# A change to a kernel

A Trainium2 kernel in raw Bass. Each change is traced through the code before it is run; then its result is given, and at the end why.

## The inputs

From the reference program:

~~~python
kernel_name = 'mk_audio_tower_d1_tok_audfeat768_r4_da238d'
~~~

The reference program's inputs, by name, type and shape:

~~~text
x: float32 [64, 256, 192]
L0_tok_W_w: float32 [192, 192]
L0_tok_W_b: float32 [192]
L0_tok_b: float32 [192]
L0_tok_V_w: float32 [1, 192]
L0_tok_V_b: float32 [1]
L0_tok_P_w: float32 [192, 192]
L0_tok_P_b: float32 [192]
L0_attn_basis_w: float32 [64, 192]
L0_attn_core: float32 [64, 64]
L0_attn_head_residual: float32 [12, 64, 64]
L0_attn_value_w: float32 [192, 192]
L0_attn_value_b: float32 [192]
L0_ffn_gate_weight: float32 [8, 192]
L0_ffn_gate_bias: float32 [8]
L0_ffn_w1: float32 [8, 128, 192]
L0_ffn_w2: float32 [8, 192, 128]
L0_ffn_w3: float32 [8, 128, 192]
L0_ffn_sw1: float32 [128, 192]
L0_ffn_sw2: float32 [192, 128]
L0_ffn_sw3: float32 [128, 192]
~~~

## The kernel

This version passes the check below. Parts that the changes do not touch are left out, as marked.

~~~python
import numpy as np
import concourse.bass as bass
from concourse import mybir
from contextlib import ExitStack
F32 = mybir.dt.float32
F16 = mybir.dt.float16
I32 = mybir.dt.int32
ALU = mybir.AluOpType
ACT = mybir.ActivationFunctionType
AX = mybir.AxisListType
B, S, D = 64, 256, 192
PL, STRIDE = 4, 2
P = (S - PL) // STRIDE + 1
NH, R = 12, 64
HD = D // NH
HV = HD + 1
U = 4
NU = NH // U
UW = U * P
NP = NH // 2
QW = NP * P
E, TOPK, G = 8, 2, 4
I = 128
NE = E + 1
CUT = D + 1 - 128
SHIFT = 2.0 ** 15
TB = 4
NG = B // TB
LAST = B + 14
KT = D // 2
LAG = 4
RING = 3
HEADS_MADE, ATTN_SPLIT, HEADS_SPLIT = 0, 2, 3
W1_MAX, W3_MAX, W2_MAX, FFN_MAX, FFN_SCALES = 1, 2, 3, 4, 5
HI_SPLITS = {6: ("w2",), 7: (("w1", 0),), 8: (("w1", 1), ("w1", 2)), 9: (("w3", 0),),
             10: (("w3", 1),), 11: (("w3", 2),)}
LO_SPLITS = {7: "w2", 8: ("w1", 0), 9: ("w1", 1), 10: ("w3", 0), 11: ("w3", 1)}
def on(n):
    return 0 <= n < B
def upto(n):
    return min(n, B - 1) + 1
def is_number(it, which):
    return isinstance(it, int) and it == which
def walk(step):
    for it in range(LAST):
        step(it)
def windows(x):
    return bass.AP(tensor=x.tensor, offset=0, ap=[[S * D, B], [STRIDE * D, P + 1], [1, PL * D]])
def audio_tower(nc, x, x_t, w_tok, b_tok, v_tok, vb_tok, p_tok, attn_w, attn_vb, core, head_res,
                gate_w, gate_b, w1, w3, w2, eye, out):
    with ExitStack() as ctx:
        def sb(name, shape, dt=F32):
            return ctx.enter_context(nc.sbuf_tensor(name, shape, dt))
        def bank(name, n=1):
            return ctx.enter_context(nc.psum_tensor(name, [128, n * 512], F32))
        def sem(name):
            return ctx.enter_context(nc.semaphore(name))
# ... lines 58 to 62 left out
        gate_bias = sb("gate_bias", [128, E])
        eye_s = sb("eye_s", [128, 128])
        eye16 = sb("eye16", [128, 128], F16)
        AW = 128 + D
# ... lines 67 to 83 left out
        NSC = 7
# ... lines 85 to 97 left out
        dot = sb("dot", [128, 2, D])
        score = sb("score", [128, 2, PL])
        win_top = sb("win_top", [P, 2, 1])
        win_e = sb("win_e", [P, 2, PL])
# ... lines 102 to 120 left out
        lat_d = sb("lat_d", [128, 2, 2 * P], F16)
        q_pair = sb("q_pair", [128, 2, QW], F16)
        q_lows = sb("q_lows", [128, 2, QW], F16)
        vals = sb("vals", [P, 2, NH, HV])
        q_a = sb("q_a", [128, RING, NH * P], F16)
        attn_raw = q_a[:].rearrange("p a n -> p (a n)").bitcast(F32)[:, 0:3 * AW].rearrange("p (a n) -> p a n", a=3)
        q_b = sb("q_b", [128, RING, NH * P], F16)
        row_max = sb("row_max", [P, 2, NH])
        max_hl = sb("max_hl", [P, 2, 128], F16)
        max_hlT = sb("max_hlT", [2 * NH, 2, P], F16)
        probs = stage[0:P, 0:4 * UW].rearrange("p (a n) -> p a n", a=4)
        ctxT = stage[:, 4 * UW:4 * UW + 2 * NU * P].rearrange("p (a n) -> p a n", a=2)
        recip = sb("recip", [P, NH])
        logits = sb("logits", [P, B, E])
        late = z2T_flat[:].bitcast(F32)
        FW = 3 * NE * I
        end = B * 3 * P // 2
        w1_raw, w3_raw = (late[:, end - m * FW:end - (m - 1) * FW].rearrange("p (a n) -> p a n", a=3) for m in (1, 2))
        w2_raw = late[:, end - 2 * FW - NE * D:end - 2 * FW].rearrange("p (e d) -> p e d", e=NE)
        ffn = {"w1": (W1, w1_raw, w1_hi, w1_lo), "w3": (W3, w3_raw, w3_hi, w3_lo)}
        choice = logits
        GW = TB * P
        over_a, over_b = (q[:].rearrange("p a n -> p (a n)") for q in (q_a, q_b))
        silu = over_a[:, 0:4 * GW].bitcast(F32).rearrange("p (a n) -> p a n", a=2)
        inner = over_b[:, 0:4 * GW].bitcast(F32).rearrange("p (a n) -> p a n", a=2)
        inner_hi = over_a[:, 4 * GW:6 * GW].rearrange("p (a n) -> p a n", a=2)
        inner_lo = over_b[:, 4 * GW:6 * GW].rearrange("p (a n) -> p a n", a=2)
        zd = q_pair[:].rearrange("p a n -> p (a n)").rearrange("p (r n) -> p r n", r=3)
        HALF = GW // 2
        sizes = (("sig", E), ("biased", E), ("masked", E), ("rank", E), ("cmp", E),
                 ("group", G), ("group_rank", G), ("group_cmp", G), ("norm", 1))
        room, at = {}, 0
        for name, width in sizes:
            room[name] = stage[0:P, at:at + B * width].rearrange("p (b e) -> p b e", e=width)
            at += B * width
        sig, biased, masked, rank, comp = (room[n] for n in ("sig", "biased", "masked", "rank", "cmp"))
        group, group_rank, group_cmp, norm = (room[n] for n in ("group", "group_rank", "group_cmp", "norm"))
        tok_bank, pool_bank, lat_bank, turn_bank = (bank(n) for n in ("tok_b", "pool_b", "lat_b_", "turn_b"))
        q_bank, max_bank, s_bank, ctx_bank = (bank(n) for n in ("q_bank", "max_b", "s_bank", "ctx_b"))
        banks = [tok_bank, pool_bank, lat_bank, s_bank, q_bank, max_bank, ctx_bank, turn_bank]
        att_ps = turn_bank[0:P, 0:NU * 128].rearrange("p (h d) -> p h d", d=32)
        lat16 = lat_bank[:, :].bitcast(F16)
        turn16 = turn_bank[:, :].bitcast(F16)
        s = {n: sem(n) for n in (
            "tok_params", "attn_params", "head_params", "w1_params", "w3_params", "w2_params",
            "amax_part", "amax_done", "prep", "consts", "tok_ready", "attn_ready", "heads_ready", "ffn_scaled",
            "ffn_hi", "ffn_lo", "zd_in0", "zd_in1", "zd_in2",
            "xT_in0", "xT_in1", "wins_in0", "wins_in1", "shifted0", "shifted1",
            "max_rows0", "max_rows1", "max_rows2", "spread0", "spread1", "spread2",
            "tok_psum", "pooledT_psum", "h_psum", "z1T_psum", "lat_psum",
            "val_psum", "q_psum", "max_psum", "s_psum", "ctx_psum", "maxT_psum", "att_psum",
            "z2T_psum", "logit_psum",
            "tanh_done", "win_exp", "pooledT_copied", "h_copied", "xn1", "z1T_copied", "lat_hi", "q_hi",
            "exp_done", "maxT_copied", "ctxT_copied", "xn2", "z2_hi", "z2T_copied",
            "score_done", "win_max_done", "win_z_done", "win_r_done", "stats1", "mv1", "lat_lo", "val_done",
            "q_lo", "max_done", "max_hi", "max_hl_done", "recip_done", "att_done", "res_done", "stats2", "mv2",
            "logits_copied",
            "prod_done", "half_done", "pooled_done", "vpe_done", "rstd_done", "shift1", "shift2",
            "z1_hi", "z1_done", "z2_done", "lat_copied",
            "gate_tanh", "gate_step", "ranks_started", "h1_psum", "h3_psum", "silu_done", "inner_done",
            "inner_hi_done", "inner_lo_done", "y_psum", "acc_done", "last_acc", "stored",
        )}
        block = ctx.enter_context(nc.Block())
        @block.sync
        def _(sp):
            for dst, src in ((w_tok_s[:], w_tok), (b_tok_s[96:128, :], b_tok), (v_tok_s[:], v_tok),
                             (vb_s[:], vb_tok), (p_tok_s[:], p_tok), (eye_s[:], eye)):
                sp.dma_start(dst, src).then_inc(s["tok_params"], 16)
            for dst, src in ((attn_raw, attn_w), (value_b[:], attn_vb), (gate_raw[:], gate_w),
                             (gate_bias[:], gate_b)):
                sp.dma_start(dst, src).then_inc(s["attn_params"], 16)
            sp.dma_start(head_raw, head_res).then_inc(s["head_params"], 16)
            sp.dma_start(core_raw, core).then_inc(s["head_params"], 16)
            def load_tokens(n):
                if on(n):
                    if n >= 2:
                        sp.wait_ge(s["tok_psum"], n - 1)
                    sp.dma_start(xT[0:KT, n % 2, :, :],
                                 x_t[n, :, :].rearrange("(t p) q -> p t q", t=2)
                                 ).then_inc(s[f"xT_in{n % 2}"], 16)
            def load_frames(n):
                if on(n):
                    if n >= 2:
                        sp.wait_ge(s["half_done"], n - 1)
                    sp.dma_start(wins[:, n % 2, :, :].rearrange("p l d -> p (l d)"),
                                 windows(x)[n, :, :]).then_inc(s[f"wins_in{n % 2}"], 16)
            def shift_scores(n):
                if on(n):
                    sp.wait_ge(s["score_done"], n + 1)
                    sp.dma_start(score[0:P, n % 2, 2:4], score[1:128, n % 2, 0:2]).then_inc(s[f"shifted{n % 2}"], 16)
            def spread_hi(n):
                if on(n):
                    sp.wait_ge(s["q_hi"], NU * (n + 1))
                    for r in (0, R):
                        for c in (0, 1):
                            sp.dma_start(q_a[r:r + R, n % RING, c * QW:(c + 1) * QW],
                                         q_pair[c * R:(c + 1) * R, n % 2, :]).then_inc(s[f"spread{n % RING}"], 16)
            def spread_lo(n):
                if on(n):
                    sp.wait_ge(s["q_lo"], NU * (n + 1))
                    for c in (0, 1):
                        sp.dma_start(q_b[0:R, n % RING, c * QW:(c + 1) * QW],
                                     q_lows[c * R:(c + 1) * R, n % 2, :]).then_inc(s[f"spread{n % RING}"], 16)
            def spread_max(n):
                if on(n):
                    sp.wait_ge(s["maxT_copied"], n + 1)
                    sp.dma_start(q_b[R:R + 2, n % RING, :].rearrange("r (h n) -> r h n", h=NH),
                                 max_hlT[:, n % 2, :]).then_inc(s[f"max_rows{n % RING}"], 16)
            def step(it):
                spread_lo(it - 12)
                spread_max(it - 12)
                load_frames(it - 6)
                load_tokens(it - 2)
                shift_scores(it - 5)
                spread_hi(it - 11)
                if is_number(it, W1_MAX - 1):
                    sp.dma_start(w1_raw, w1.rearrange("p (a n) -> p a n", a=3)).then_inc(s["w1_params"], 16)
                if is_number(it, W3_MAX - 1):
                    sp.dma_start(w3_raw, w3.rearrange("p (a n) -> p a n", a=3)).then_inc(s["w3_params"], 16)
                if is_number(it, W2_MAX - 1):
                    sp.dma_start(w2_raw, w2).then_inc(s["w2_params"], 16)
            walk(step)
            def copy_last_block(k):
                if k < 2 * NG:
                    g = k % NG
                    if k < NG:
                        sp.wait_ge(s["z2T_copied"], TB * (g + 1))
                    if k >= 3:
                        sp.wait_ge(s["h3_psum"], k - 2 if k < NG + 3 else NG + E * (k - NG - 2))
                    sp.dma_start(zd[R:128, k % 3, :].rearrange("p (b n) -> p b n", b=TB),
                                 z2T[0:R, TB * g:TB * g + TB, 1, :]).then_inc(s[f"zd_in{k % 3}"], 16)
            sp.wait_ge(s["q_hi"], NU * B)
            sp.wait_ge(s["max_done"], NU * B)
            for r in range(RING):
                sp.wait_ge(s[f"spread{r}"], 16 * 6 * ((B - 1 - r) // RING + 1))
            for k in range(NG + 3):
                copy_last_block(k)
            def store(first, count):
                for rows in (slice(0, 112), slice(112, P)):
                    sp.dma_start(out[first:first + count, rows, :].rearrange("b p d -> p b d"),
                                 res[rows, first:first + count, :]).then_inc(s["stored"], 16)
            for g in range(NG - 1):
                sp.wait_ge(s["acc_done"], E * (g + 1) + NG)
                store(TB * g, TB)
                copy_last_block(NG + 3 + g)
            for half_ in range(2):
                sp.wait_ge(s["last_acc"], half_ + 1)
                store(B - TB + 2 * half_, 2)
            sp.wait_ge(s["stored"], 2 * 16 * (NG + 1))
        @block.gpsimd
        def _(pool):
            for m, (place, value) in enumerate((
                    (xT[KT:KT + 1, :, 1, :], 1.0), (pooled[:, :, D:D + 1], 1.0), (vals[:, :, :, HD:HV], 1.0),
                    (q_b[R:128, :, :], 0.0), (lat_b[R:128, :, :], 0.0), (lat_b[R:R + 2, :, :], SHIFT),
                    (eps[:], 1e-5), (minus_half[:], -0.5), (lat_d[:], 0.0), (max_hl[:], 0.0), (mv[:], 1.0))):
# ... lines 276 to 301 left out
            def both(n):
                return 0 <= n < B + LAG
# ... lines 304 to 320 left out
            def first_shift(n):
                if on(n):
                    pool.wait_ge(s["rstd_done"], n + 1)
                    pool.tensor_scalar(shift[:, n % 2, 0:1], mv[:, n % 2, 0, 0:1], rstd[:, n % 2, 0:1], -1.0,
                                       ALU.mult, ALU.mult).then_inc(s["shift1"], 1)
            def second_shift(n):
                if LAG <= n < B + LAG:
                    pool.wait_ge(s["rstd_done"], n + 1)
                    pool.tensor_scalar(shift[:, n % 2, 1:2], mv[:, n % 2, 1, 0:1], rstd[:, n % 2, 1:2], -1.0,
                                       ALU.mult, ALU.mult).then_inc(s["shift2"], 1)
            def first_hi(n):
                if on(n):
                    pool.wait_ge(s["xn1"], n + 1)
                    if n >= 2:
                        pool.wait_ge(s["z1T_psum"], n - 1)
                    pool.tensor_copy(z1[:, n % 2, 0:D], xn1[:, n % 2, :]).then_inc(s["z1_hi"], 1)
            def first_lo(n):
                if on(n):
                    pool.wait_ge(s["z1_hi"], n + 1)
                    pool.tensor_tensor(z1[:, n % 2, D:2 * D], xn1[:, n % 2, :], z1[:, n % 2, 0:D],
                                       ALU.subtract).then_inc(s["z1_done"], 1)
            def latent_copy(n):
                if on(n):
                    pool.wait_ge(s["lat_hi"], n + 1)
                    pool.tensor_copy(lat_b[0:R, n % RING, :], lat_a[0:R, n % RING, :]).then_inc(s["lat_copied"], 1)
            def second_lo(n):
                if on(n):
                    pool.wait_ge(s["xn2"], n + 1)
                    pool.wait_ge(s["z2_hi"], n + 1)
                    pool.tensor_tensor(z2[:, n % 2, D:2 * D], xn2[:, n % 2, :], z2[:, n % 2, 0:D],
                                       ALU.subtract).then_inc(s["z2_done"], 1)
# ... lines 352 to 359 left out
            def step(it):
                second_lo(it - 13)
                variance(it - 8)
                power_of(it - 8)
                first_shift(it - 8)
                first_hi(it - 8)
                first_lo(it - 8)
                latent_copy(it - 9)
                weigh(it - 5)
                second_shift(it - 8)
                halve(it - 5)
                pool_up(it - 5)
                if is_number(it, FFN_MAX):
                    pool.wait_ge(s["amax_part"], 4)
                    pool.partition_all_reduce(amax_all[:, W1:NSC], amax[:, W1:NSC], 128,
                                              bass.bass_isa.ReduceOp.absmax).then_inc(s["amax_done"], 1)
                if it == B + 12:
                    inner_los(0, 0)
# ... lines 378 to 387 left out
        def _(act):
            def tanh(n):
                if on(n):
                    act.wait_ge(s["tok_psum"], n + 1)
                    act.activation(tok_bank[:, 0:2 * D], tok_bank[:, 0:2 * D], ACT.Tanh).then_inc(s["tanh_done"], 1)
            def window_exp(n):
                if on(n):
                    act.wait_ge(s["win_max_done"], n + 1)
                    if n >= 2:
                        act.wait_ge(s["prod_done"], n - 1)
                        act.wait_ge(s["win_z_done"], n - 1)
                    act.activation(win_e[:, n % 2, :], score[0:P, n % 2, :], ACT.Exp,
                                   bias=win_top[:, n % 2, :]).then_inc(s["win_exp"], 1)
            def copy_pooledT(n):
                if on(n):
                    act.wait_ge(s["pooledT_psum"], n + 1)
                    if n >= 2:
                        act.wait_ge(s["h_psum"], n - 1)
                    act.activation(pooledT[:, n % 2, :], pool_bank[:, 0:2 * P],
                                   ACT.Copy).then_inc(s["pooledT_copied"], 1)
            def copy_h(n):
                if on(n):
                    act.wait_ge(s["h_psum"], n + 1)
                    act.wait_ge(s["win_r_done"], n + 1)
                    act.activation(res[:, n, :], pool_bank[0:P, 0:D], ACT.Copy,
                                   scale=win_r[:, n % 2, :]).then_inc(s["h_copied"], 1)
            def first_norm(n):
                if on(n):
                    act.wait_ge(s["shift1"], n + 1)
                    if n >= 2:
                        act.wait_ge(s["z1_done"], n - 1)
                    act.activation(xn1[:, n % 2, :], res[:, n, :], ACT.Identity, bias=shift[:, n % 2, 0:1],
                                   scale=rstd[:, n % 2, 0:1]).then_inc(s["xn1"], 1)
            def copy_z1T(n):
                if on(n):
                    act.wait_ge(s["z1T_psum"], n + 1)
                    if n >= 2:
                        act.wait_ge(s["lat_psum"], n - 1)
                        act.wait_ge(s["val_psum"], n - 1)
                    act.activation(z1T[:, n % 2, :, :], lat16[:, 0:384].rearrange("p (c n) -> p c n", c=3)[:, :, 0:P],
                                   ACT.Copy).then_inc(s["z1T_copied"], 1)
            def latent_low_rows(n):
                if on(n):
                    act.wait_ge(s["lat_psum"], n + 1)
                    if n >= 2:
                        act.wait_ge(s["max_psum"], NU * (n - 1))
                    act.activation(lat_d[R:128, n % 2, P:2 * P], lat_bank[R:128, 0:P], ACT.Copy)
            def latent_high_rows(n):
                if on(n):
                    act.activation(lat_d[0:R, n % 2, 0:P], lat_bank[0:R, 0:P], ACT.Copy)
            def latent_again(n):
                if on(n):
                    if n >= RING:
                        act.wait_ge(s["s_psum"], NU * (n - RING + 1))
                    act.activation(lat_a[0:R, n % RING, :], lat_bank[0:R, 0:P], ACT.Copy).then_inc(s["lat_hi"], 1)
            def query_hi(u, n):
                if on(n):
                    act.wait_ge(s["q_psum"], NU * n + u + 1)
                    if n >= 2 and u == 0:
                        act.wait_ge(s[f"spread{(n - 2) % RING}"], 16 * 6 * ((n - 2) // RING + 1))
                    act.activation(q_pair[:, n % 2, u * 2 * P:(u + 1) * 2 * P], q_bank[:, 0:2 * P],
                                   ACT.Copy).then_inc(s["q_hi"], 1)
            def copy_maxT(n):
                if on(n):
                    act.wait_ge(s["maxT_psum"], n + 1)
                    if n >= 2:
                        act.wait_ge(s[f"max_rows{(n - 2) % RING}"], 16 * ((n - 2) // RING + 1))
                    act.activation(max_hlT[:, n % 2, :], lat16[0:2 * NH, 0:P], ACT.Copy).then_inc(s["maxT_copied"], 1)
            def exps(u, n):
                if on(n):
                    if u == 0 and n == 0:
                        act.wait_ge(s["heads_ready"], 1)
                    act.wait_ge(s["s_psum"], NU * n + u + 1)
                    if n >= 2 or n == 1 and u:
                        act.wait_ge(s["ctx_psum"], n if u else n - 1)
                    act.activation(probs[:, (NU * n + u) % 4, :], s_bank[0:P, 0:UW], ACT.Exp,
                                   scale=exp_scale[0:P, :]).then_inc(s["exp_done"], 1)
            def copy_ctxT(n):
                if on(n):
                    act.wait_ge(s["ctx_psum"], n + 1)
                    if n >= 2:
                        act.wait_ge(s["att_psum"], n - 1)
                    act.activation(ctxT[:, n % 2, :], ctx_bank[:, 0:NU * P], ACT.Copy).then_inc(s["ctxT_copied"], 1)
            def second_norm(n):
                if on(n):
                    act.wait_ge(s["shift2"], n + 1)
                    if n >= 2:
                        act.wait_ge(s["z2_done"], n - 1)
                    act.activation(xn2[:, n % 2, :], res[:, n, :], ACT.Identity, bias=shift[:, (n + LAG) % 2, 1:2],
                                   scale=rstd[:, (n + LAG) % 2, 1:2]).then_inc(s["xn2"], 1)
            def second_hi(n):
                if on(n):
                    act.wait_ge(s["shift2"], n + 1)
                    if n >= 2:
                        act.wait_ge(s["z2T_psum"], n - 1)
                    act.activation(z2[:, n % 2, 0:D], res[:, n, :], ACT.Identity, bias=shift[:, (n + LAG) % 2, 1:2],
                                   scale=rstd[:, (n + LAG) % 2, 1:2]).then_inc(s["z2_hi"], 1)
            def copy_z2T(n):
                if on(n):
                    act.wait_ge(s["z2T_psum"], n + 1)
                    act.activation(z2T[:, n, :, :], turn16[:, 0:384].rearrange("p (c n) -> p c n", c=3)[:, :, 0:P],
                                   ACT.Copy).then_inc(s["z2T_copied"], 1)
            def silus(n, half_):
                act.wait_ge(s["h1_psum"], n + 1)
                if n >= 2:
                    act.wait_ge(s["inner_done"], 2 * (n - 1))
                act.activation(silu[:, half_, :], banks[half_][:, 0:TB * P], ACT.Silu,
                               scale=power[:, W1:W1 + 1]).then_inc(s["silu_done"], 1)
            def inner_his(n, half_):
                for m in range(2):
                    act.wait_ge(s["inner_done"], 2 * n + m + 1)
                    if n >= 2 and m == 0:
                        act.wait_ge(s["y_psum"], n - 1)
                    part = slice(m * HALF, (m + 1) * HALF)
                    act.activation(inner_hi[:, half_, part], inner[:, half_, part],
                                   ACT.Copy).then_inc(s["inner_hi_done"], 1)
            def step(it):
                copy_ctxT(it - 11)
                query_hi(2, it - 9)
                copy_z1T(it - 8)
                exps(0, it - 10)
                second_hi(it - 12)
                latent_low_rows(it - 8)
                latent_high_rows(it - 8)
                latent_again(it - 8)
                second_norm(it - 12)
                exps(1, it - 10)
                copy_h(it - 6)
                query_hi(0, it - 8)
                copy_maxT(it - 9)
                exps(2, it - 10)
                first_norm(it - 7)
                window_exp(it - 3)
                query_hi(1, it - 8)
                tanh(it - 1)
                copy_pooledT(it - 5)
                copy_z2T(it - 13)
                for part in HI_SPLITS.get(it, ()) if isinstance(it, int) else ():
                    if part == "w2":
                        act.wait_ge(s["ffn_scaled"], 1)
                        act.activation(w2_hi[:], w2_raw, ACT.Copy,
                                       scale=inverse[:, W2:W2 + 1]).then_inc(s["ffn_hi"], 1)
                    else:
                        c, raw, hi, lo = ffn[part[0]]
                        act.activation(hi[:, part[1], :], raw[:, part[1], :], ACT.Copy,
                                       scale=inverse[:, c:c + 1]).then_inc(s["ffn_hi"], 1)
                if it == B + 11:
                    silus(0, 0)
                if it == B + 12:
                    inner_his(0, 0)
                    silus(1, 1)
                if it == B + 13:
                    inner_his(1, 1)
            walk(step)
            act.wait_ge(s["logits_copied"], B)
            act.activation(logits[:], logits[:], ACT.Tanh, scale=gate_scale[0:P, :]).then_inc(s["gate_tanh"], 1)
            for n in range(2, NE * NG):
                silus(n, n % 2)
                inner_his(n, n % 2)
        @block.vector
        def _(dve):
            prepared = [0]
            def link(ins):
                prepared[0] += 1
                ins.then_inc(s["prep"], 1)
                dve.wait_ge(s["prep"], prepared[0])
            def scale_of(c0, c1):
                link(dve.tensor_scalar(amax_all[:, c0:c1], amax_all[:, c0:c1], 2.0 ** -100, None, ALU.max))
                link(dve.tensor_scalar(power[:, c0:c1].bitcast(I32), amax_all[:, c0:c1].bitcast(I32),
                                       0x7F800000, None, ALU.bitwise_and))
                link(dve.reciprocal(inverse[:, c0:c1], power[:, c0:c1]))
            def split(hi, lo, raw, lo_raw, hi_part, c):
                link(dve.tensor_scalar(hi, raw, inverse[:, c:c + 1], None, ALU.mult))
                link(dve.scalar_tensor_tensor(lo, lo_raw, inverse[:, c:c + 1], hi_part, ALU.mult, ALU.subtract))
            link(dve.memset(ctx_bank[:, :], 0.0))
            dve.wait_ge(s["tok_params"], 16 * 6)
            link(dve.tensor_copy(eye16[:], eye_s[:]))
            dve.tensor_tensor(w_tok_s[96:128, 1, :], w_tok_s[96:128, 1, :], b_tok_s[96:128, :],
                              ALU.add).then_inc(s["tok_ready"], 1)
            def biggest(c, src, axis):
                return dve.tensor_reduce(amax[:, c:c + 1], src, axis, ALU.max, apply_absolute_value=True)
# ... lines 569 to 592 left out
            def split_heads():
                pair_raw = head_raw.rearrange("p (q a) s -> p q (a s)", a=2)
                split(head_hi[:], head_lo[:], pair_raw, pair_raw, head_hi[:], HEADS)
                link(dve.tensor_tensor(exp_scale[:], power[:, BASIS:BASIS + 1], power[:, BASIS:BASIS + 1], ALU.mult))
                link(dve.tensor_tensor(exp_scale[:], exp_scale[:], power[:, HEADS:HEADS + 1], ALU.mult))
                dve.tensor_scalar(exp_scale[:], exp_scale[:], R ** -0.5, None, ALU.mult).then_inc(s["heads_ready"], 1)
            def measure(c, params, raw):
                dve.wait_ge(params, 16)
                biggest(c, raw, AX.XY).then_inc(s["amax_part"], 1)
            def scale_ffn():
                dve.wait_ge(s["amax_done"], 2)
                scale_of(W1, NSC)
                link(dve.tensor_scalar(inner_scale[:], inverse[:, W1:W1 + 1], 0.25, None, ALU.mult))
                link(dve.tensor_tensor(down_scale[:], power[:, W1:W1 + 1], power[:, W3:W3 + 1], ALU.mult))
                link(dve.tensor_tensor(down_scale[:], down_scale[:], power[:, W2:W2 + 1], ALU.mult))
                dve.tensor_scalar(down_scale[:], down_scale[:], 4.0, None, ALU.mult).then_inc(s["ffn_scaled"], 1)
            def split_lo(part):
                last = ("w3", 2) if part == ("w3", 1) else part
                done = [p for i in sorted(HI_SPLITS) for p in HI_SPLITS[i]].index(last) + 1
                dve.wait_ge(s["ffn_hi"], done)
                if part == "w2":
                    dve.scalar_tensor_tensor(w2_lo[:], w2_raw, inverse[:, W2:W2 + 1], w2_hi[:],
                                             ALU.mult, ALU.subtract).then_inc(s["ffn_lo"], 1)
                else:
                    (c, raw, hi, lo), tile = ffn[part[0]], part[1]
                    rows, src = (slice(0, 128), 0) if tile == 0 else (slice(0, R), 1) if c == W1 else (slice(R, 128), 2)
                    dve.scalar_tensor_tensor(lo[rows, tile, :], raw[rows, src, :], inverse[rows, c:c + 1],
                                             hi[rows, src, :], ALU.mult, ALU.subtract).then_inc(s["ffn_lo"], 1)
            def score_token(c, n):
                if on(n):
                    if c == 0:
                        dve.wait_ge(s["tanh_done"], n + 1)
                        if n >= 2:
                            dve.wait_ge(s["win_exp"], n - 1)
                    ins = dve.tensor_tensor_reduce(
                        out=dot[:, c, :], in0=tok_bank[:, c * D:(c + 1) * D], in1=v_tok_s[:], scale=1.0,
                        scalar=vb_s[:, 0:1], op0=ALU.mult, op1=ALU.add, accum_out=score[:, n % 2, c:c + 1])
                    if c == 1:
                        ins.then_inc(s["score_done"], 1)
            def window_max(n):
                if on(n):
                    dve.wait_ge(s[f"shifted{n % 2}"], 16 * (n // 2 + 1))
                    dve.tensor_reduce(win_top[:, n % 2, :], score[0:P, n % 2, :], AX.X, ALU.max,
                                      negate=True).then_inc(s["win_max_done"], 1)
            def window_sum(n):
                if on(n):
                    dve.wait_ge(s["win_exp"], n + 1)
                    if n >= 2:
                        dve.wait_ge(s["pooledT_psum"], n - 1)
                    dve.tensor_reduce(pooled[:, n % 2, D:D + 1], win_e[:, n % 2, :], AX.X,
                                      ALU.add).then_inc(s["win_z_done"], 1)
            def window_recip(n):
                if on(n):
                    dve.wait_ge(s["win_z_done"], n + 1)
                    if n >= 2:
                        dve.wait_ge(s["h_copied"], n - 1)
                    dve.reciprocal(win_r[:, n % 2, :], pooled[:, n % 2, D:D + 1]).then_inc(s["win_r_done"], 1)
            def first_stats(n):
                if on(n):
                    dve.wait_ge(s["h_copied"], n + 1)
                    if n >= 1:
                        dve.wait_ge(s["mv1"], n)
                    dve.bn_stats(stats[:, 0, :], res[:, n, :]).then_inc(s["stats1"], 1)
            def first_mean(n):
                if on(n):
                    dve.wait_ge(s["stats1"], n + 1)
                    if n >= 2:
                        dve.wait_ge(s["shift1"], n - 1)
                    dve.bn_aggr(mv[:, n % 2, 0, :], stats[:, 0, :]).then_inc(s["mv1"], 1)
            def latent_lo(n):
                if on(n):
                    dve.wait_ge(s["lat_hi"], n + 1)
                    dve.tensor_tensor(lat_a[R:128, n % RING, :], lat_bank[R:128, 0:P], lat_d[R:128, n % 2, P:2 * P],
                                      ALU.subtract).then_inc(s["lat_lo"], 1)
            def value_copy(n):
                if on(n):
                    dve.wait_ge(s["val_psum"], n + 1)
                    if n >= 2:
                        dve.wait_ge(s["ctx_psum"], n - 1)
                    dve.scalar_tensor_tensor(
                        vals[:, n % 2, :, 0:HD], max_bank[0:P, 0:D].rearrange("p (h d) -> p h d", d=HD),
                        power[0:P, VALUE:VALUE + 1], value_b[0:P, :].rearrange("p (h d) -> p h d", d=HD),
                        ALU.mult, ALU.add).then_inc(s["val_done"], 1)
            def query_lo(u, n):
                if on(n):
                    dve.wait_ge(s["q_hi"], NU * n + u + 1)
                    cols = slice(u * 2 * P, (u + 1) * 2 * P)
                    dve.tensor_tensor(q_lows[:, n % 2, cols], q_bank[:, 0:2 * P], q_pair[:, n % 2, cols],
                                      ALU.subtract).then_inc(s["q_lo"], 1)
            def maxima(u, n):
                if on(n):
                    dve.wait_ge(s["max_psum"], NU * n + u + 1)
                    dve.tensor_reduce(row_max[:, n % 2, :].rearrange("p (a q) -> p q a", a=2)[:, 2 * u:2 * u + 2, :],
                                      max_bank[0:P, 0:UW].rearrange("p (q a m) -> p q a m", q=2, a=2),
                                      AX.X, ALU.max).then_inc(s["max_done"], 1)
# ... lines 688 to 700 left out
            def attention_recip(n):
                if on(n):
                    dve.wait_ge(s["att_psum"], n + 1)
                    dve.reciprocal(recip[:], att_ps[:, :, HD]).then_inc(s["recip_done"], 1)
# ... lines 705 to 710 left out
            def residual(n):
                if on(n):
                    dve.wait_ge(s["att_done"], n + 1)
                    row = res[:, n, :].rearrange("p (h d) -> p h d", d=HD)
                    dve.tensor_tensor(row, att_ps[:, :, 0:HD], row, ALU.add).then_inc(s["res_done"], 1)
# ... lines 716 to 727 left out
            def gate_logits(n):
                if on(n):
                    dve.wait_ge(s["logit_psum"], n + 1)
                    dve.tensor_reduce(logits[:, n, :], turn_bank[0:P, 0:2 * E].rearrange("p (c e) -> p e c", c=2),
                                      AX.X, ALU.add).then_inc(s["logits_copied"], 1)
# ... lines 733 to 752 left out
            def step(it):
                attention_scale(it - 11)
                max_hi(it - 9)
                residual(it - 11)
                latent_lo(it - 8)
                second_stats(it - 11)
                max_lo(it - 9)
                second_mean(it - 11)
                value_copy(it - 9)
                first_stats(it - 6)
                window_recip(it - 4)
                query_lo(0, it - 8)
                window_max(it - 3)
                gate_logits(it - 14)
                first_mean(it - 6)
                maxima(0, it - 8)
                window_sum(it - 3)
                query_lo(1, it - 8)
                score_token(0, it - 1)
                maxima(1, it - 8)
                score_token(1, it - 1)
                query_lo(2, it - 8)
                attention_recip(it - 10)
                maxima(2, it - 8)
                if is_number(it, HEADS_MADE):
                    make_heads()
                if is_number(it, ATTN_SPLIT):
                    split_attn()
                if is_number(it, HEADS_SPLIT):
                    split_heads()
                if is_number(it, W1_MAX):
                    measure(W1, s["w1_params"], w1_raw[:, 0:2, :])
                if is_number(it, W3_MAX):
                    measure(W3, s["w3_params"], w3_raw[:, 0:2, :])
                if is_number(it, W2_MAX):
                    measure(W2, s["w2_params"], w2_raw)
                if is_number(it, FFN_SCALES):
                    scale_ffn()
                if isinstance(it, int) and it in LO_SPLITS:
                    split_lo(LO_SPLITS[it])
                if it == B + 11:
                    inners(0, 0)
                if it == B + 13:
                    inners(1, 1)
            walk(step)
            steps = [0]
            def then(ins):
                steps[0] += 1
                ins.then_inc(s["gate_step"], 1)
                dve.wait_ge(s["gate_step"], steps[0])
            def compare(out_, val, tmp, n, d):
                then(dve.tensor_tensor(tmp[:, :, 0:n - d], val[:, :, 0:n - d], val[:, :, d:n], ALU.is_ge))
                then(dve.tensor_tensor(out_[:, :, d:n], out_[:, :, d:n], tmp[:, :, 0:n - d], ALU.add))
                then(dve.tensor_tensor(out_[:, :, 0:n - d], out_[:, :, 0:n - d], tmp[:, :, 0:n - d], ALU.subtract))
            def of_group(values):
                return (values.rearrange("p b g -> p (b g)").unsqueeze(2).to_broadcast([P, B * G, E // G]))
# ... lines 809 to 843 left out
            gate_part(0)
            for n in range(1, NG):
                inners(n + 1, (n + 1) % 2)
                accumulate(n, n, E, n % 2)
                gate_part(n)
            def experts(g, last=False):
                for e in range(E):
                    n = NG + E * g + e
                    if not (last and e == E - 1):
                        inners(n + 1, 1 - e % 2)
                    accumulate(n, g, e, e % 2)
            for g in range(NG):
                experts(g, last=(g == NG - 1))
        @block.tensor
        def _(pe):
            def mm(out_, lhsT, rhs, start=True, stop=True):
                return pe.matmul(out_, lhsT, rhs, start=start, stop=stop)
            def split_product(out_, left, right):
                terms = [(0, 0), (1, 0), (2, 0), (0, 1), (1, 1)]
                for m, (tile, lo) in enumerate(terms):
                    last = mm(out_, left(tile, lo), right(tile, lo), start=(m == 0), stop=(m == len(terms) - 1))
                return last
            def norm_transposes(dst16, z, par):
                for c in range(3):
                    last = pe.transpose(dst16[:, c * 128:c * 128 + P], z[:, par, c * 128:(c + 1) * 128],
                                        eye16[0:P, 0:P])
                return last
            def token_layer(c, n):
                if on(n):
                    if c == 0:
                        if n == 0:
                            pe.wait_ge(s["consts"], 11)
                            pe.wait_ge(s["tok_ready"], 1)
                        pe.wait_ge(s[f"xT_in{n % 2}"], 16 * (n // 2 + 1))
                        if n >= 1:
                            pe.wait_ge(s["score_done"], n)
                    for tile, k in enumerate((KT, KT + 1)):
                        last = mm(tok_bank[:, c * D:(c + 1) * D], xT[0:k, n % 2, tile, c * 128:(c + 1) * 128],
                                  w_tok_s[0:k, tile, :], start=(tile == 0), stop=(tile == 1))
                    if c == 1:
                        last.then_inc(s["tok_psum"], 1)
            def bank_free(*readers):
                for done, n in readers:
                    if on(n):
                        pe.wait_ge(done, n + 1)
                        return
            def pooled_transposes(n, *readers):
                if on(n):
                    bank_free(*readers)
                    pe.wait_ge(s["pooled_done"], n + 1)
                    pe.wait_ge(s["win_z_done"], n + 1)
                    for tile, at in enumerate((0, CUT)):
                        last = pe.transpose(pool_bank[:, tile * P:(tile + 1) * P], pooled[:, n % 2, at:at + 128],
                                            eye_s[0:P, 0:P])
                    last.then_inc(s["pooledT_psum"], 1)
            def pooled_layer(n, *readers):
                if on(n):
                    bank_free(*readers)
                    pe.wait_ge(s["pooledT_copied"], n + 1)
                    for tile in range(2):
                        last = mm(pool_bank[0:P, 0:D], pooledT[:, n % 2, tile * P:(tile + 1) * P], p_tok_s[:, tile, :],
                                  start=(tile == 0), stop=(tile == 1))
                    last.then_inc(s["h_psum"], 1)
            def first_transposes(n, *readers):
                if on(n):
                    bank_free(*readers)
                    pe.wait_ge(s["z1_done"], n + 1)
                    norm_transposes(lat16, z1, n % 2).then_inc(s["z1T_psum"], 1)
            def latent_layer(n, *readers):
                if on(n):
                    if n == 0:
                        pe.wait_ge(s["attn_ready"], 1)
                    bank_free(*readers)
                    pe.wait_ge(s["z1T_copied"], n + 1)
                    split_product(lat_bank[:, 0:P], lambda tile, lo: (attn_lo if lo else attn_hi)[:, tile, 0:128],
                                  lambda tile, lo: z1T[:, n % 2, tile, :]).then_inc(s["lat_psum"], 1)
            def max_transpose(n, *readers):
                if on(n):
                    bank_free(*readers)
                    pe.wait_ge(s["max_hl_done"], n + 1)
                    pe.transpose(lat16[:, 0:P], max_hl[:, n % 2, :], eye16[0:P, 0:P]).then_inc(s["maxT_psum"], 1)
            def queries(u, n):
                if on(n):
                    if u == 0 and n == 0:
                        pe.wait_ge(s["heads_ready"], 1)
                    if u == 0:
                        pe.wait_ge(s["lat_lo"], n + 1)
                    if n >= 1 or u:
                        pe.wait_ge(s["q_lo"], NU * n + u)
                    for k in range(2):
                        o = q_bank[:, k * P:(k + 1) * P]
                        mm(o, head_hi[:, 2 * u + k, :], lat_a[:, n % RING, :], stop=False)
                        last = mm(o, head_lo[:, 2 * u + k, :], lat_a[:, n % RING, :], start=False)
                    last.then_inc(s["q_psum"], 1)
            def max_scores(u, n, vals_before=-1):
                if on(n):
                    pe.wait_ge(s["q_hi"], NU * n + u + 1)
                    bank_free((s["val_done"], vals_before))
                    if n >= 1 or u:
                        pe.wait_ge(s["max_done"], NU * n + u)
                    for k in range(2):
                        c = (2 * u + k) * P
                        last = mm(max_bank[0:P, k * 2 * P:(k + 1) * 2 * P], q_pair[:, n % 2, c:c + P],
                                  lat_d[:, n % 2, :])
                    last.then_inc(s["max_psum"], 1)
# ... lines 949 to 958 left out
            def scores(u, n):
                if on(n):
# ... lines 961 to 967 left out
                    cols = slice(u * UW, (u + 1) * UW)
                    mm(s_bank[0:P, 0:UW], lat_a[:, n % RING, :], q_a[:, n % RING, cols], stop=False)
                    mm(s_bank[0:P, 0:UW], lat_b[:, n % RING, :], q_b[:, n % RING, cols],
                       start=False).then_inc(s["s_psum"], 1)
            def weighted(n):
                if on(n):
                    pe.wait_ge(s["exp_done"], NU * (n + 1))
                    pe.wait_ge(s["val_done"], n + 1)
                    if n >= 1:
                        pe.wait_ge(s["ctxT_copied"], n)
                    for u in range(NU):
                        for h in range(U):
                            last = pe.matmul(ctx_bank[32 * h:32 * h + HV, u * P:(u + 1) * P], vals[:, n % 2, u * U + h, :],
                                             probs[:, (NU * n + u) % 4, h * P:(h + 1) * P],
                                             start=True, stop=True, tile_position=(0, 32 * h))
                    last.then_inc(s["ctx_psum"], 1)
            def attention_transposes(n, *readers):
                if on(n):
                    bank_free(*readers)
                    pe.wait_ge(s["ctxT_copied"], n + 1)
                    for u in range(NU):
                        last = pe.transpose(turn_bank[0:P, u * 128:(u + 1) * 128], ctxT[:, n % 2, u * P:(u + 1) * P],
                                            eye_s[:])
                    last.then_inc(s["att_psum"], 1)
            def second_transposes(n, *readers):
                if on(n):
                    bank_free(*readers)
                    pe.wait_ge(s["z2_done"], n + 1)
                    norm_transposes(turn16, z2, n % 2).then_inc(s["z2T_psum"], 1)
            def gate_layer(n, *readers):
                if on(n):
                    bank_free(*readers)
                    pe.wait_ge(s["z2T_copied"], n + 1)
                    for tile in range(3):
                        last = mm(turn_bank[0:P, 0:2 * E], z2T[:, n, tile, :],
                                  gate_hl[:, tile, :, :].rearrange("p c e -> p (c e)"),
                                  start=(tile == 0), stop=(tile == 2))
                    last.then_inc(s["logit_psum"], 1)
            def wait_all(*readers):
                for name, count in readers:
                    pe.wait_ge(s[name], count)
            def tile_of(n):
                return (n, E) if n < NG else ((n - NG) // E, (n - NG) % E)
            def full_row(n, first, opens):
# ... lines 1012 to 1017 left out
                if opens and n >= 2:
                    pe.wait_ge(s[read], each * (n - 1))
                mm(h, hi[:, 0, cols], z[:, :, 0, :], start=opens, stop=False)
                mm(h, hi[:, 1, cols], z[:, :, 1, :], start=False, stop=False)
                mm(h, hi[:, 2, cols], z[:, :, 2, :], start=False, stop=False)
                last = mm(h, lo[:, 0, cols], z[:, :, 0, :], start=False, stop=not opens)
                if not opens:
                    last.then_inc(s[done], 1)
            def full_rows(n, opens):
                full_row(n, 0, opens)
                full_row(n, 2, opens)
            def half_rows(n, opens):
                g, e = tile_of(n)
                z = z2T[:, TB * g:TB * g + TB, :, :]
                cols = slice(e * I, (e + 1) * I)
                h1, h3 = (banks[first + n % 2][:, 0:TB * P] for first in (0, 2))
                k = n if n < NG else NG + g
                if opens and n >= 2:
                    pe.wait_ge(s["silu_done"], n - 1)
                    pe.wait_ge(s["inner_done"], 2 * (n - 1))
                pe.wait_ge(s[f"zd_in{k % 3}"], 16 * (k // 3 + 1))
                a = mm(h1, w1_lo[0:R, 1, cols], z[0:R, :, 1, :], start=opens, stop=not opens)
                b = mm(h3, w3_lo[R:128, 1, cols], zd[R:128, k % 3, :], start=opens, stop=not opens)
                if not opens:
                    a.then_inc(s["h1_psum"], 1)
                    b.then_inc(s["h3_psum"], 1)
            def down(n, e, half_):
                if n >= 2:
                    pe.wait_ge(s["acc_done"], n - 1)
                for b in range(TB):
                    if b % 2 == 0:
                        pe.wait_ge(s["inner_lo_done"], 2 * n + 1 + b // 2)
                    y = banks[4 + 2 * half_ + b // 2][0:P, (b % 2) * 256:(b % 2) * 256 + D]
                    cols = slice(b * P, (b + 1) * P)
                    mm(y, inner_hi[:, half_, cols], w2_hi[:, e, :], stop=False)
                    mm(y, inner_hi[:, half_, cols], w2_lo[:, e, :], start=False, stop=False)
                    last = mm(y, inner_lo[:, half_, cols], w2_hi[:, e, :], start=False)
                last.then_inc(s["y_psum"], 1)
            def step(it):
                max_transpose(it - 9, (s["lat_lo"], it - 8), (s["z1T_copied"], it - 8), (s["maxT_copied"], it - 10))
                scores(2, it - 10)
                gate_layer(it - 14, (s["res_done"], it - 11), (s["z2T_copied"], it - 14), (s["logits_copied"], it - 15))
                token_layer(1, it - 1)
                max_scores(0, it - 8, vals_before=it - 9)
                queries(1, it - 8)
                second_transposes(it - 13, (s["logits_copied"], it - 14), (s["res_done"], it - 11), (s["z2T_copied"], it - 14))
                pooled_transposes(it - 5, (s["h_copied"], it - 6), (s["pooledT_copied"], it - 6))
                weighted(it - 10)
                max_scores(1, it - 8)
                queries(2, it - 8)
                first_transposes(it - 7, (s["maxT_copied"], it - 9), (s["lat_lo"], it - 8), (s["z1T_copied"], it - 8))
                scores(0, it - 9)
                attention_transposes(it - 10, (s["z2T_copied"], it - 13), (s["logits_copied"], it - 14), (s["res_done"], it - 11))
                max_scores(2, it - 8)
                latent_layer(it - 7, (s["z1T_copied"], it - 7), (s["maxT_copied"], it - 9), (s["lat_lo"], it - 8))
                token_layer(0, it)
                scores(1, it - 9)
                pooled_layer(it - 5, (s["pooledT_copied"], it - 5), (s["h_copied"], it - 6))
                value_layer(it - 8, 2, it - 8)
                queries(0, it - 7)
                if it == B + 8:
                    wait_all(("score_done", B), ("maxT_copied", B), ("lat_lo", B), ("z2T_copied", TB),
                             ("ffn_hi", 7), ("ffn_lo", 5))
                    full_row(0, 0, True)
                if it == B + 9:
                    full_row(0, 2, True)
                if it == B + 10:
                    wait_all(("h_copied", B), ("exp_done", NU * B), ("z2T_copied", 3 * TB))
                    half_rows(0, False)
                    half_rows(1, True)
                if it == B + 11:
                    full_row(1, 0, False)
                if it == B + 12:
                    full_row(1, 2, False)
                if it == B + 13:
                    wait_all(("q_lo", NU * B), ("max_done", NU * B), ("val_done", B), ("ctxT_copied", B))
                    down(0, E, 0)
            walk(step)
            wait_all(("logits_copied", B), ("res_done", B), ("z2T_copied", B))
            for n in range(2, NE * NG, 2):
                full_rows(n, True)
                half_rows(n, False)
                half_rows(n + 1, True)
                down(n - 1, tile_of(n - 1)[1], 1)
                full_rows(n + 1, False)
                down(n, tile_of(n)[1], 0)
            down(NE * NG - 1, E - 1, 1)
def kernel(**inputs):
    import concourse.bacc as bacc
    from concourse.bass_utils import run_bass_kernel_spmd
    v = {n: np.asarray(a) for n, a in inputs.items()}
    f32 = np.float32
    def two_tiles(w, bias):
        t = np.zeros((128, 2, D), f32)
        t[:, 0] = w.T[0:128]
        t[128 - CUT:127, 1] = w.T[128:D]
        t[127, 1] = bias
        return t
    def three_tiles(w):
        t = w.T
        return np.stack([t[0:128], np.concatenate([t[128:D], t[0:R]]), t[R:D]], 1)
    def halves(w, bias):
        t = np.zeros((128, 2, D), f32)
        t[0:KT] = w.T.reshape(2, KT, D).transpose(1, 0, 2)
        t[KT, 1] = bias
        return t
# ... lines 1124 to 1130 left out
    laid = {
# ... lines 1132 to 1140 left out
        "core": np.tile(v["L0_attn_core"], (2, 1)),
        "head_res": np.tile(heads, (2, 1, 1)),
# ... lines 1143 to 1151 left out
    for name, a in laid.items():
        a = np.ascontiguousarray(a)
        arrays[f"in_{name}"] = a
        args.append(nc.dram_tensor(f"in_{name}", a.shape, mybir.dt.from_np(a.dtype), kind="ExternalInput").ap())
    args.append(nc.dram_tensor("out", (B, P, D), F32, kind="ExternalOutput").ap())
# ... lines 1157 to 1160 left out
~~~

## The check

Each version is built for the chip and then run in the instruction-level simulator with its race detector on. The run must end, and the outputs must be finite and agree with the reference within bounds. A version can fail by a data race, a semaphore race, a deadlock, NaN or inf, wrong values, a read of memory that it has not written, or a refusal by the build. The simulator fills memory that was never written with NaN and refuses most reads of bytes that still belong to an earlier tile.

## Change 1, to the kernel above

~~~diff
--- before.py
+++ after.py
@@ -204,10 +204,6 @@
                         sp.wait_ge(s["half_done"], n - 1)
                     sp.dma_start(wins[:, n % 2, :, :].rearrange("p l d -> p (l d)"),
                                  windows(x)[n, :, :]).then_inc(s[f"wins_in{n % 2}"], 16)
-            def shift_scores(n):
-                if on(n):
-                    sp.wait_ge(s["score_done"], n + 1)
-                    sp.dma_start(score[0:P, n % 2, 2:4], score[1:128, n % 2, 0:2]).then_inc(s[f"shifted{n % 2}"], 16)
             def spread_hi(n):
                 if on(n):
                     sp.wait_ge(s["q_hi"], NU * (n + 1))
@@ -231,7 +227,6 @@
                 spread_max(it - 12)
                 load_frames(it - 6)
                 load_tokens(it - 2)
-                shift_scores(it - 5)
                 spread_hi(it - 11)
                 if is_number(it, W1_MAX - 1):
                     sp.dma_start(w1_raw, w1.rearrange("p (a n) -> p a n", a=3)).then_inc(s["w1_params"], 16)
@@ -440,6 +435,10 @@
                     if n >= RING:
                         act.wait_ge(s["s_psum"], NU * (n - RING + 1))
                     act.activation(lat_a[0:R, n % RING, :], lat_bank[0:R, 0:P], ACT.Copy).then_inc(s["lat_hi"], 1)
+            def shift_scores(n):
+                if on(n):
+                    act.wait_ge(s["score_done"], n + 1)
+                    act.dma_start(score[0:P, n % 2, 2:4], score[1:128, n % 2, 0:2]).then_inc(s[f"shifted{n % 2}"], 16)
             def query_hi(u, n):
                 if on(n):
                     act.wait_ge(s["q_psum"], NU * n + u + 1)
@@ -504,6 +503,7 @@
             def step(it):
                 copy_ctxT(it - 11)
                 query_hi(2, it - 9)
+                shift_scores(it - 2)
                 copy_z1T(it - 8)
                 exps(0, it - 10)
                 second_hi(it - 12)
~~~

### Trace

1. Diff by hunk.
 - Hunk 1 deletes `shift_scores` on SP: wait on `score_done`, DMA `score[1:128, n % 2, 0:2]` to `score[0:P, n % 2, 2:4]`, +16 on `shifted0/1`.
 - Hunk 2 deletes the SP call `shift_scores(it - 5)`.
 - Hunk 3 defines the same body on ACT.
 - Hunk 4 calls `shift_scores(it - 2)` on ACT between `query_hi(2, it - 9)` and `copy_z1T(it - 8)`.

2. Deletion: did another SP DMA lean on the `score_done` wait? Its companions carry their own waits.
 - `load_tokens` waits `tok_psum`, and `load_frames` waits `half_done`.
 - `spread_hi(n)` overwrites `q_a` slot n%3, last read by `scores(2, n-3)` in PE step n+7. It waits `q_hi` >= 3(n+1), which follows `queries(2, n)` in PE step n+8. The Trainium skill's tensor engine page has matmuls start and complete in program order, so that read is over.
 - `spread_lo` waits `q_lo`, which follows the same matmuls.
 - `spread_max(n)` waits `maxT_copied`, fed by PE step n+9, also later.
 - The weight loads run at SP steps 0, 1 and 2, before the first deleted call at step 5.
 - The tail waits on `q_hi`, `max_done`, `spread`, `z2T_copied`, `h3_psum`, `acc_done`, `last_acc` and `stored`. None needed `score_done`.

3. Is the DMA legal from ACT? P = (256-4)//2+1 = 127, so source rows 1..127 and destination rows 0..126 both number 127, with two fp32 each, SBUF to SBUF, without cast or accumulate. The skill's DMA page makes a DMA issued from ACT an HWDGE DMA, like SP's. 127 partitions give k = 1, with roughly 127 short runs, far below 65,535 descriptors. Columns 0:2 and 2:4 do not overlap.

4. Does the DMA read finished scores? `score_token(1, n)` carries `ins.then_inc(s["score_done"], 1)`, and `score_token(0, n)` is earlier on the strict-FIFO DVE. ACT waits for n+1 before issuing: n=0 waits 1, n=30 waits 31, n=63 waits 64. Both columns are therefore covered by the awaited count.

5. Can the DMA overwrite columns 2:4 of a slot still being read? For n=2, slot 0, the earlier readers are `window_max(0)` and `window_exp(0)`. `score_token(0, 2)` waits `win_exp` >= 1, so `window_exp(0)` has completed; that activation itself waited `win_max_done` >= 1. The `score_done` >= 3 wait then orders the DMA. The chain is the same for n=30 with n=28, and for n=63 with n=61.

6. Can columns 0:2 be rewritten while the DMA reads them? `score_token(0, n+2)` waits `win_exp` >= n+1, hence `window_exp(n)`, hence `win_max_done` n+1, hence `window_max(n)`, whose wait is `s[f"shifted{n % 2}"], 16 * (n // 2 + 1)`. That is the full count of DMA n. ACT's own later read of `score` needs `win_max_done`, so issue order on ACT is never relied upon.

7. Could two DMAs meet one `shifted` wait? n=0 brings `shifted0` to 16, n=2 to 32, n=62 to 512; n=63 brings `shifted1` to 512. DMA n+2 cannot issue until `score_done` n+3, which by step 6 follows the wait on DMA n. Parities use separate semaphores. No increments mix.

8. Does the ACT wait close a cycle? At ACT step it, the wait is `score_done` >= it-1, from DVE step it-1.
 - First trip: step 2 waits 1. That needs `tanh(0)` in ACT step 1, and `token_layer(1, 0)` in PE step 1. DVE step 0's `make_heads` is left out and is not guessed at; the old ACT step 3 already waited on DVE step 3 through `window_exp(0)`.
 - Middle trip, it=32: needs `score_token(1, 30)` in DVE step 31. Before it, DVE needs `query_hi(0/1, 23)`, `latent_again(23)`, `copy_h(25)`, `window_exp(28)` and `tanh(30)`, all in ACT step 31, and `shifted` for n=28, issued in ACT step 30.
 - `query_lo(2, 23)` needs `query_hi(2, 23)` from ACT step 32, but it follows `score_token(1, 30)` on DVE, and that ACT call precedes the shift anyway.
 - PE step 31 before `max_scores(1, 23)` asks for `exps(2, 21)`, in ACT step 31, and earlier work. `scores` is partly unseen.
 - Last: it=65, n=63, needs DVE step 64, before the tail's special calls.

9. Do the weight splits bend this order? DVE step 11 ends with `split_lo(("w3", 1))`, waiting on `ffn_hi` from ACT step 11. ACT step 12 asks for `score_token(1, 10)`, earlier in DVE step 11. Dependencies keep pointing backward.

10. Is `window_max` fed in time? `window_max(n)` is in DVE step n+3 and its DMA issues in ACT step n+2, so it is ahead by a step. SP loses only waits.

11. Weighing: no fault emerged. The riskiest access is the ACT-issued write to `score[0:P, n % 2, 2:4]`; it is closed by `dve.wait_ge(s["win_exp"], n - 1)` behind `act.wait_ge(s["score_done"], n + 1)`. The forecast is that the version passes.

Verdict before the run: it passes the check (chance of passing: 94 in 100).

### Result

The version passed the check.

## Why change 1 passed

A near version failed with a data race:

~~~text
PsumBankConflict: PSUM bank conflict (core 0): Activation READ(tok_b) and the earlier PE WRITE(tok_b) both use PSUM bank 0, partitions 0-31, and nothing orders them: the earlier instruction is PE instruction #9 and engine Activation is only synchronized with PE instructions through #8.
Prior Instruction I-13703 :  PE Matmult wait:S[score_done]>=1 out=[dt.float32@tok_b_set+384:[[512, 127], [1, 2]]] in=[dt.float32@score_set:[[8, 128], [1, 2]], dt.float32@eye_s_set+1:[[128, 128], [1, 127]]] start_tensor_calc=True stop_tensor_calc=True tile_size=(128, 128) tile_position=(0, 0)  update:S[shift_psum]++1
[cut]
~~~

From that version to this one (the hunks that bear on the fault; 2 others are left out):

~~~diff
--- before.py
+++ after.py
@@ -160,5 +160,4 @@
         banks = [tok_bank, pool_bank, lat_bank, s_bank, q_bank, max_bank, ctx_bank, turn_bank]
         att_ps = turn_bank[0:P, 0:NU * 128].rearrange("p (h d) -> p h d", d=32)
-        next_scores = tok_bank[0:P, 2 * D:2 * D + 4].rearrange("p (a c) -> p a c", a=2)
         lat16 = lat_bank[:, :].bitcast(F16)
         turn16 = turn_bank[:, :].bitcast(F16)
@@ -437,4 +436,8 @@
                         act.wait_ge(s["s_psum"], NU * (n - RING + 1))
                     act.activation(lat_a[0:R, n % RING, :], lat_bank[0:R, 0:P], ACT.Copy).then_inc(s["lat_hi"], 1)
+            def shift_scores(n):
+                if on(n):
+                    act.wait_ge(s["score_done"], n + 1)
+                    act.dma_start(score[0:P, n % 2, 2:4], score[1:128, n % 2, 0:2]).then_inc(s[f"shifted{n % 2}"], 16)
             def query_hi(u, n):
                 if on(n):
@@ -628,7 +632,5 @@
             def window_max(n):
                 if on(n):
-                    dve.wait_ge(s["shift_psum"], n + 1)
-                    dve.tensor_copy(score[0:P, n % 2, 2:4], next_scores[:, n % 2, :]).then_inc(s["shifted"], 1)
-                    dve.wait_ge(s["shifted"], n + 1)
+                    dve.wait_ge(s[f"shifted{n % 2}"], 16 * (n // 2 + 1))
                     dve.tensor_reduce(win_top[:, n % 2, :], score[0:P, n % 2, :], AX.X, ALU.max,
                                       negate=True).then_inc(s["win_max_done"], 1)
@@ -881,10 +883,4 @@
                     if c == 1:
                         last.then_inc(s["tok_psum"], 1)
-            def shift_scores(n):
-                if on(n):
-                    pe.wait_ge(s["score_done"], n + 1)
-                    if n >= 2:
-                        pe.wait_ge(s["shifted"], n - 1)
-                    mm(next_scores[:, n % 2, :], eye_s[:, 1:128], score[:, n % 2, 0:2]).then_inc(s["shift_psum"], 1)
             def bank_free(*readers):
                 for done, n in readers:
@@ -1068,5 +1064,4 @@
                 pooled_transposes(it - 5, (s["h_copied"], it - 6), (s["pooledT_copied"], it - 6))
                 weighted(it - 10)
-                shift_scores(it - 2)
                 max_scores(1, it - 8)
                 queries(2, it - 8)
~~~

The shift from rows 1 to 127 down to rows 0 to 126 must read finished scores, finish before `window_max`, and never touch something another engine is using unordered. It does all three: `act.wait_ge(s["score_done"], n + 1)` opens it, `dve.wait_ge(s[f"shifted{n % 2}"], 16 * (n // 2 + 1))` takes the full count, and `score_token(0, n)` waits `win_exp` >= n-1 before the slot is reused. Both ends of the `act.dma_start` are `score` in SBUF.

The near version did the shift as a PE matmul into `next_scores`, columns 384 on of `tok_bank`. The printed matmul waits `S[score_done]>=1`, so n = 0, run in PE step 2 after `token_layer(1, 1)`. The conflicting Activation read is likely `tanh(1)`: its wait, `tok_psum` >= 2, is met by `token_layer(1, 1)`, before the shift matmul, which matches "only synchronized with PE instructions through #8". `tanh` reads columns 0 to 383, so no element is shared; the skill's PSUM rule, ordering by bank and quadrant, decides it, and the message agrees. With the DMA, bank 0 keeps only `token_layer`, `tanh` and `score_token` during these steps, chained by `tok_psum`, `tanh_done` and `score_done`.

On a chip. No chip run of this version is shown, and a pass in the simulator leaves that open.

The trace in hindsight. The forecast was right. Steps 4 to 7 decided it: finished source, free destination, safe reuse and the full `shifted` counts; 512 on each parity recounts correctly. Step 8's order also recounts: ACT step 32 needs DVE step 31. Step 10 is false in "SP loses only waits": SP also loses one `dma_start` per n, 64 in all, which ACT now issues. Step 8 leaned partly on left-out lines (`make_heads`, `scores`), and said so; the pass settles its doubt about a cycle in the simulator.

To carry over. When a cross-partition shift moves between engines, check its source wait, its completion wait and the reuse of its slot. If it lands in PSUM, check every other engine's access to that bank and quadrant, even at disjoint columns.
